# A change to a kernel

A Trainium2 kernel in raw Bass for eight cores. Each change is traced through the code before it is run; then its result is given, and at the end why.

## The inputs

From the reference program:

~~~python
kernel_name = 'mk_sandwich_d1_jaxref_4096_e2ca48'
def setup_inputs(seed: int = 0):
    np.random.seed(seed)
    _w = jnp.asarray
    def _L0_attn_setup():
        import jax, jax.numpy as jnp
        import numpy as np
        H = 4096
        D = H // 4
        key = jax.random.key(seed)
        k1, k2, k3, k4, k5 = jax.random.split(key, 5)
        x = jax.random.normal(k1, (4, 4096, H), dtype=jnp.float32)
        s_in = 1.0 / np.sqrt(H)
        Wqkv = jax.random.normal(k2, (H, 3 * D), dtype=jnp.float32) * s_in
        bqkv = jax.random.normal(k3, (3 * D,), dtype=jnp.float32) * 0.01
        Wo = jax.random.normal(k4, (D, H), dtype=jnp.float32) * (1.0 / np.sqrt(D))
        bo = jax.random.normal(k5, (H,), dtype=jnp.float32) * 0.01
        return {'x': x, 'Wqkv': Wqkv, 'bqkv': bqkv, 'Wo': Wo, 'bo': bo}
    _L0_attn_in = _L0_attn_setup()
    def _L0_ffn_setup():
        import jax, jax.numpy as jnp
        import numpy as np
        HID, INT, LAT, NE, K = (4096, 8192, 2048, 8, 2)
        LN_EPS = 1e-05
        def _layernorm(x, gamma, beta):
            mu = jnp.mean(x, axis=-1, keepdims=True)
            var = jnp.var(x, axis=-1, keepdims=True)
            return (x - mu) * jax.lax.rsqrt(var + LN_EPS) * gamma + beta
        key = jax.random.key(seed)
        ks = jax.random.split(key, 8)
        s = lambda d: 1.0 / np.sqrt(d)
        return {'hidden_states': jax.random.normal(ks[0], (4, 2048, HID), jnp.float32), 'gate_w': jax.random.normal(ks[1], (HID, NE), jnp.float32) * s(HID), 'up_w': jax.random.normal(ks[2], (HID, INT), jnp.float32) * s(HID), 'down_w': jax.random.normal(ks[3], (INT, HID), jnp.float32) * s(INT), 'fc1_w': jax.random.normal(ks[4], (HID, LAT), jnp.float32) * s(HID), 'fc2_w': jax.random.normal(ks[5], (LAT, HID), jnp.float32) * s(LAT), 'expert_w': jax.random.normal(ks[6], (LAT, LAT), jnp.float32), 'ln_gamma': jnp.ones((HID,), jnp.float32), 'ln_beta': jnp.zeros((HID,), jnp.float32)}
    _L0_ffn_in = _L0_ffn_setup()
    _d = {
        "L0_attn_x": _L0_attn_in["x"],
        "L0_attn_Wqkv": _L0_attn_in["Wqkv"],
        "L0_attn_bqkv": _L0_attn_in["bqkv"],
        "L0_attn_Wo": _L0_attn_in["Wo"],
        "L0_attn_bo": _L0_attn_in["bo"],
        "L0_ffn_gate_w": _L0_ffn_in["gate_w"],
        "L0_ffn_up_w": _L0_ffn_in["up_w"],
        "L0_ffn_down_w": _L0_ffn_in["down_w"],
        "L0_ffn_fc1_w": _L0_ffn_in["fc1_w"],
        "L0_ffn_fc2_w": _L0_ffn_in["fc2_w"],
        "L0_ffn_expert_w": _L0_ffn_in["expert_w"],
        "L0_ffn_ln_gamma": _L0_ffn_in["ln_gamma"],
        "L0_ffn_ln_beta": _L0_ffn_in["ln_beta"],
    }
    _x0 = _d["L0_attn_x"]
    _d["L0_attn_x"] = jax.random.normal(jax.random.fold_in(jax.random.key(seed), 1), (4, 2048, 4096), dtype=_x0.dtype)
    del _x0
    return _d
~~~

## The kernel

This version passes the check below. Parts that the changes do not touch are left out, as marked.

~~~python
import contextlib
import numpy as np
import ml_dtypes
import concourse.bass as bass
import concourse.mybir as mybir
F32 = mybir.dt.float32
BF16 = mybir.dt.bfloat16
AF = mybir.ActivationFunctionType
ALU = mybir.AluOpType
AX = mybir.AxisListType
B, S, H = 4, 2048, 4096
TOK = 1024
D = 1024
EPS = 1e-5
INT = 8192
LAT = 2048
NE = 8
KB = 1024
DGE = 4096
BASE = 4224
bf16 = ml_dtypes.bfloat16
XORD = (2, 3, 0, 1)
def o_koth(dc, b):
    if dc < 4:
        return 4 * (b - 2) + dc
    return 2 * dc + (b - 2)
def o_voth(j, b, tc):
    return 16 + 8 * j + 4 * (b - 2) + tc
def o_q(dc, b):
    return 48 + 2 * dc + b
def o_kown(dc, b):
    return 64 + 2 * dc + b
def o_vown(j, b, tc):
    return 80 + 8 * j + 4 * b + tc
def is_v(o):
    return 16 <= o < 48 or o >= 80
def n_kq(o):
    if o < 16:
        return o + 1
    if o < 48:
        return 16
    return 16 + o - 47 if o < 80 else 48
def n_v(o):
    if o < 48:
        return o - 15
    return 32 if o < 80 else 32 + o - 79
def f_fc1(lc, h):
    return lc + 2 * h if lc < 2 else 2 * lc + h
RING = (192, 176, 184, 200, 64)
F_EX, F_UA, F_UB = 32, 64, 128
T_EX, T_UA, T_DA, T_UB, T_DB, T_END = 16, 24, 56, 104, 136, 160
def ring_slot(n):
    if n == 0:
        return 0
    if n < 3:
        return 4 + n
    if n >= T_DB:
        return (n - T_DB) % 4
    return (n - 2) % 5
def prev_tile(n):
    return max(m for m in range(n) if ring_slot(m) == ring_slot(n))
def ring_count(n):
    return 16 * sum(1 for m in range(n + 1) if ring_slot(m) == ring_slot(n))
def build_program():
    nc = bass.Bass("TRN2", target_bir_lowering=False, dynamic_dma_scratch_size=DGE)
    def din(name, shape, dt=F32):
        return nc.dram_tensor(name, shape, dt, kind="ExternalInput")
    xb = din("xb", [4, 128, 32, 512])
    xn = din("xn", [8, 128, H])
    Wq = din("Wq", [8, 128, 32, 128])
    Wk = din("Wk", [8, 128, 32, 128])
    Wv = din("Wv", [8, 128, 16, 256])
    Wo = din("Wo", [8, 128, 8, 512])
    Wf1 = din("Wf1", [16, 128, 32, 128])
    Wex = din("Wex", [8, 128, 2, 16, 128])
    Wup = din("Wup", [64, 128, 32, 128])
    Wf2 = din("Wf2", [8, 2, 128, 8, 512])
    WdA = din("WdA", [8, 4, 128, 8, 512])
    WdB = din("WdB", [8, 2, 128, 8, 512])
    WdB2 = din("WdB2", [8, 128, 6, 512])
    WdC = din("WdC", [10, 128, H])
    Wg = din("Wg", [128, 32, NE])
    cst = din("cst", [128, 17])
    bo_d = din("bo_d", [1, H])
    gam_d = din("gam_d", [1, H])
    bet_d = din("bet_d", [1, H])
    ones_bf = din("ones_bf", [128, 128], BF16)
    ident_bf = din("ident_bf", [128, 128], BF16)
    ident_f = din("ident_f", [128, 128])
    ones_f = din("ones_f", [128, 128])
    out_d = nc.dram_tensor("out", [8, 128, H], F32, kind="ExternalOutput")
    y_d = nc.dram_tensor("y_d", [8, 128, H], F32, kind="Internal")
    pa_d = nc.dram_tensor("pa_d", [8, 128, H], F32, kind="Internal")
    pb_d = nc.dram_tensor("pb_d", [8, 128, H], F32, kind="Internal")
    es = contextlib.ExitStack()
    def at(name, shape, dt, off):
        return nc.alloc_sbuf_tensor_at(name, shape, dt, offset=BASE + int(off))
    Ko = at("Ko", [128, 8, TOK], BF16, 0)
    Vo = at("Vo", [128, 8, D], BF16, 16 * KB)
    Kn = at("Kn", [128, 8, TOK], BF16, 32 * KB)
    Vn = at("Vn", [128, 8, D], BF16, 48 * KB)
    qb = at("qb", [128, 8, TOK], BF16, 64 * KB)
    XOFF = {2: 80, 3: 112, 0: 144, 1: 176}
    xc = {b: at(f"xc{b}", [128, 32, 512], BF16, XOFF[b] * KB) for b in range(4)}
    w1 = [at(f"w1_{s}", [128, 4096], BF16, (32 + 8 * s) * KB) for s in range(5)]
    wa = [at(f"wa_{s}", [128, 4096], BF16, (80 + 8 * s) * KB) for s in range(4)]
    m_rep = at("m_rep", [128, 512], F32, 72 * KB)
    t_rep = at("t_rep", [128, 512], F32, 74 * KB)
    sq = [at(f"sq{s}", [128, 2, 512], BF16, (76 + 2 * s) * KB) for s in range(2)]
    qst = [at(f"qst{s}", [128, 512], F32, (112 + 2 * s) * KB) for s in range(2)]
    PT = [at(f"PT{h}", [128, 16, 512], BF16, (144 + 16 * h) * KB) for h in range(2)]
    Pb = [at(f"Pb{s}", [128, 2048], BF16, (176 + 4 * s) * KB) for s in range(2)]
    ao = [at(f"ao{h}", [128, 8, 512], BF16, (192 + 8 * h) * KB) for h in range(2)]
    wo = [at(f"wo{f}", [128, 8, 512], BF16, ((112 + 8 * f) if f < 4 else (80 + 8 * (f - 4))) * KB)
          for f in range(8)]
    xs = [at(f"xs{s}", [128, H], F32, (144 + 16 * s) * KB) for s in range(2)]
    bo_rep = at("bo_rep", [128, H], F32, 176 * KB)
    ob = [at(f"ob{s}", [128, H], BF16, (64 + 8 * s) * KB) for s in range(2)]
    hid = [at(f"hid{h}", [128, 32, 512], BF16, 32 * h * KB) for h in range(2)]
    wf = [at(f"wf{s}", [128, 4096], BF16, RING[s] * KB) for s in range(5)]
    wf += [at(f"wf{5 + s}", [128, 4096], BF16, (144 + 8 * s) * KB) for s in range(2)]
    lat = at("lat", [128, 16, TOK], BF16, 80 * KB)
    moe = at("moe", [128, 16, TOK], BF16, 144 * KB)
    hb = at("hb", [128, 32, TOK], BF16, 80 * KB)
    sta = [at(f"sta{s}", [128, 512], F32, (72 + 2 * s) * KB) for s in range(4)]
    stb = [at(f"stb{s}", [128, 512], F32, (64 + 2 * s) * KB) for s in range(8)]
    wc = [at(f"wc{k}", [128, H], BF16, (8 * k if k < 6 else 144 + 8 * (k - 6)) * KB) for k in range(10)]
    pt = [at(f"pt{s}", [128, H], F32, o * KB) for s, o in enumerate((80, 96, 64))]
    gam = at("gam", [128, H], F32, 176 * KB)
    bet = at("bet", [128, H], F32, 192 * KB)
    yb = at("yb", [128, H], F32, 48 * KB)
    junk2 = [at(f"junk2_{k}", [128, 2048], BF16, (112 + 8 * k) * KB) for k in range(2)]
    MISC = 208 * KB
    r_rep = [at(f"r_rep{b}", [128, 512], F32, MISC + 2 * KB * b) for b in range(4)]
    s_rep = at("s_rep", [128, TOK], F32, MISC)
    rl = [at(f"rl{s}", [128, 512], BF16, MISC + 4 * KB + KB * s) for s in range(2)]
    junk = [at(f"junk{k}", [128, 1024], BF16, MISC + (4 + 2 * k) * KB) for k in range(2)]
    mo = [MISC + 8 * KB]
    def small(name, shape, dt=F32):
        n = int(np.prod(shape[1:])) * (4 if dt == F32 else 2)
        o = mo[0]
        mo[0] += (n + 31) // 32 * 32
        return at(name, shape, dt, o)
    onb = small("onb", [128, 128], BF16)
    idb = small("idb", [128, 128], BF16)
    idf = small("idf", [128, 128])
    gw = small("gw", [128, 32, NE], BF16)
    cs = small("cs", [128, 17])
    rcol = small("rcol", [128, 16])
    mx4 = small("mx4", [128, 2, 4])
    nmx = small("nmx", [128, 2])
    ncol = small("ncol", [128, 2])
    rsum = small("rsum", [128, 2])
    rrec = small("rrec", [128, 2])
    so = small("so", [128, 8, 8])
    so2 = small("so2", [128, 8, 4])
    ysum = small("ysum", [128, 8, 2])
    vyq = small("vyq", [128, 8, 4])
    c1 = small("c1", [128, 8, 10])
    cy = small("cy", [128, 8])
    epse = small("epse", [128, 8])
    vy = small("vy", [128, 8])
    mx8 = small("mx8", [128, 8, 8])
    scol = small("scol", [128, 8])
    sv1 = at("sv1", [128, 8, 8], F32, 117 * KB)
    sv2 = at("sv2", [128, 8, 4], F32, 117 * KB + 256)
    zs1 = at("zs1", [128, 8, 2], F32, 117 * KB + 384)
    zs2 = at("zs2", [128, 8, 2], F32, 117 * KB + 448)
    onf = small("onf", [128, 128])
    c2 = at("c2", [128, 8, 16], F32, 116 * KB)
    assert BASE + mo[0] <= nc.sbuf_usable_end, mo[0]
    bqc, bvc, epsc = cs[:, 0:8], cs[:, 8:16], cs[:, 16:17]
    psp = es.enter_context(nc.psum_tensor("psp", [128, 8, 512], F32))
    def psb(bank):
        return psp[:, bank].bitcast(BF16).rearrange("p (a b) -> p a b", b=128)
    def sem(name):
        return es.enter_context(nc.semaphore(name))
    s_cst, s_gw = sem("s_cst"), sem("s_gw")
    x_ld = [sem(f"x_ld{b}") for b in range(4)]
    x2_ld = [sem(f"x2_ld{p}") for p in range(4)]
    w1_ld = [sem(f"w1_ld{s}") for s in range(5)]
    wa_ld = [sem(f"wa_ld{s}") for s in range(4)]
    wo_ld = [sem(f"wo_ld{f}") for f in range(8)]
    wf_ld = [sem(f"wf_ld{s}") for s in range(7)]
    wc_ld = sem("wc_ld")
    sq_rdy, sq_use, st_sum, st_var, st_sd = (sem(n) for n in ("sq_rdy", "sq_use", "st_sum", "st_var", "st_sd"))
    xc_rdy, r_rdy, rc_mm, rc_cp = (sem(n) for n in ("xc_rdy", "r_rdy", "rc_mm", "rc_cp"))
    qkv_mm, kq_ev, q_b, v_ev = (sem(n) for n in ("qkv_mm", "kq_ev", "q_b", "v_ev"))
    s_mm, s_max, p_exp, p_nrm, t_mm, pt_ev, pv_mm, pv_ev = (
        sem(n) for n in ("s_mm", "s_max", "p_exp", "p_nrm", "t_mm", "pt_ev", "pv_mm", "pv_ev"))
    bo_ld = sem("bo_ld")
    xs_ld = [sem(f"xs_ld{s}") for s in range(2)]
    y_st = [sem(f"y_st{s}") for s in range(2)]
    o_mm, o_ev, o_sq, o_var, o_sd, yh, h_bias, h_tok, vy_sq, ht_mm, ht_ev = (
        sem(n) for n in ("o_mm", "o_ev", "o_sq", "o_var", "o_sd", "yh", "h_bias", "h_tok", "vy_sq", "ht_mm", "ht_ev"))
    f_mm, lat_ev, moe_ev, rl_ev, h_ev = (sem(n) for n in ("f_mm", "lat_ev", "moe_ev", "rl_ev", "h_ev"))
    g_mm, g_top, sr_mm, sr_cp = (sem(n) for n in ("g_mm", "g_top", "sr_mm", "sr_cp"))
    wt_used, dn_mm, pa_ev, pb_ev, vv_ev = (sem(n) for n in ("wt_used", "dn_mm", "pa_ev", "pb_ev", "vv_ev"))
    pa_st = [sem(f"pa_st{s}") for s in range(4)]
    pa_ld = [sem(f"pa_ld{s}") for s in range(8)]
    pb_st = [sem(f"pb_st{s}") for s in range(8)]
    pt_ld = [sem(f"pt_ld{s}") for s in range(3)]
    g_ld, b_ld, yb_ld = sem("g_ld"), sem("b_ld"), sem("yb_ld")
    v_sq, v_var, v_sd, z_rdy, z_sq, z_var, z_sd, z_c, w_rdy, o_add = (
        sem(n) for n in ("v_sq", "v_var", "v_sd", "z_rdy", "z_sq", "z_var", "z_sd", "z_c", "w_rdy", "o_add"))
    o_st = [sem(f"o_st{s}") for s in range(3)]
    s_onf, sq_add, own_sum, own_mm = (sem(n) for n in ("s_onf", "sq_add", "own_sum", "own_mm"))
    def tokens(tc):
        return slice((tc % 4) * 128, (tc % 4) * 128 + 128)
    def pool(g):
        def load_x(b, p):
            return g.dma_start(xc[b][:, 8 * p:8 * p + 8], xb[b, :, 8 * p:8 * p + 8])
        def load_w1(n):
            if n >= 5:
                m = n - 5
                last = o_koth(m, 3) if m < 8 else o_voth((m - 8) // 2, 3, 3)
                g.wait_ge(qkv_mm, last + 1)
            src = Wk[n].rearrange("p a b -> p (a b)") if n < 8 else Wv[n - 8].rearrange("p a b -> p (a b)")
            g.dma_start(w1[n % 5][:], src).then_inc(w1_ld[n % 5], 16)
        for p in range(4):
            load_x(2, p).then_inc(x2_ld[p], 16)
        g.dma_start(gw[:], Wg[:]).then_inc(s_gw, 16)
        for n in range(4):
            load_w1(n)
        for p in range(4):
            load_x(3, p).then_inc(x_ld[3], 16)
        load_w1(4)
        load_w1(5)
        for p in range(4):
            load_x(0, p).then_inc(x_ld[0], 16)
        for n in range(6, 10):
            load_w1(n)
        for p in range(4):
            load_x(1, p).then_inc(x_ld[1], 16)
        for n in range(10, 16):
            load_w1(n)
        for n in range(8):
            s = (1, 2, 3, 0)[n % 4]
            if n < 4:
                m = (11, 12, 13, 15)[n]
                g.wait_ge(qkv_mm, o_voth((m - 8) // 2, 3, 3) + 1)
            else:
                g.wait_ge(qkv_mm, o_q(n - 4, 1) + 1)
            g.dma_start(w1[s][:], Wq[n].rearrange("p a b -> p (a b)")).then_inc(w1_ld[s], 16)
        for n in range(16):
            if n == 0:
                g.wait_ge(qkv_mm, o_voth(3, 2, 3) + 1)
            if n == 4:
                g.wait_ge(q_b, 16)
                for f in range(4):
                    g.dma_start(wo[f][:], Wo[f]).then_inc(wo_ld[f], 16)
            if n >= 4:
                m = n - 4
                g.wait_ge(qkv_mm, (o_kown(m, 1) if m < 8 else o_vown((m - 8) // 2, 1, 3)) + 1)
            src = Wk[n].rearrange("p a b -> p (a b)") if n < 8 else Wv[n - 8].rearrange("p a b -> p (a b)")
            g.dma_start(wa[n % 4][:], src).then_inc(wa_ld[n % 4], 16)
        for f in range(4, 8):
            g.wait_ge(qkv_mm, o_vown(2 + (f - 4) // 2, 1, 3) + 1)
            g.dma_start(wo[f][:], Wo[f]).then_inc(wo_ld[f], 16)
        def free_slot(n):
            if n == 0:
                g.wait_ge(o_mm, 32)
            elif n < 3:
                g.wait_ge(y_st[0], 64)
                g.wait_ge(vy_sq, 28)
            elif n < 5:
                g.wait_ge(o_ev, 64)
            elif n == 5:
                g.wait_ge(o_mm, 64)
            elif n == 6:
                g.wait_ge(ht_mm, 28)
            else:
                m = prev_tile(n)
                if m < T_EX:
                    g.wait_ge(f_mm, f_fc1(m, 1) + 1)
                elif m < T_UA:
                    g.wait_ge(f_mm, F_EX + 4 * (m - T_EX) + 4)
                elif m < T_DA:
                    g.wait_ge(f_mm, F_UA + 2 * (m - T_UA) + 2)
                elif m < T_UB:
                    fb, t = divmod(m - T_DA, 6)
                    if t < 5:
                        g.wait_ge(wt_used, 5 * fb + t + 1)
                    else:
                        g.wait_ge(dn_mm, 8 * fb + 8)
                elif m < T_DB:
                    g.wait_ge(f_mm, F_UB + 2 * (m - T_UB) + 2)
                else:
                    fb, t = divmod(m - T_DB, 3)
                    if t < 2:
                        g.wait_ge(wt_used, 40 + 2 * fb + t + 1)
                    else:
                        g.wait_ge(dn_mm, 64 + 8 * fb + 8)
        for n in range(T_END):
            free_slot(n)
            s = ring_slot(n)
            dst = wf[s][:]
            if n < T_EX:
                src = Wf1[n].rearrange("p a b -> p (a b)")
            elif n < T_UA:
                src = Wex[n - T_EX].rearrange("p a b c -> p (a b c)")
            elif n < T_DA:
                src = Wup[n - T_UA].rearrange("p a b -> p (a b)")
            elif n < T_UB:
                fb, t = divmod(n - T_DA, 6)
                src = (Wf2[fb, t] if t < 2 else WdA[fb, t - 2]).rearrange("p a b -> p (a b)")
            elif n < T_DB:
                src = Wup[32 + n - T_UB].rearrange("p a b -> p (a b)")
            else:
                fb, t = divmod(n - T_DB, 3)
                src = (WdB[fb, t] if t < 2 else WdB2[fb]).rearrange("p a b -> p (a b)")
                if t == 2:
                    dst = wf[s][:, 0:3072]
            g.dma_start(dst, src).then_inc(wf_ld[s], 16)
            if n < T_DB and n >= T_UB and (n - T_UB) % 6 == 5 and n < T_UB + 24:
                k = 6 + (n - T_UB) // 6
                g.wait_ge(dn_mm, 64)
                g.dma_start(wc[k][:], WdC[k]).then_inc(wc_ld, 16)
            if n >= T_DB and (n - T_DB) % 3 == 2 and 1 <= (n - T_DB) // 3 <= 6:
                k = (n - T_DB) // 3 - 1
                g.wait_ge(f_mm, F_UB + 64)
                g.dma_start(wc[k][:], WdC[k]).then_inc(wc_ld, 16)
    def pe(t):
        def bank_of(o):
            if o >= 4:
                if is_v(o - 4):
                    t.wait_ge(v_ev, n_v(o - 4))
                else:
                    t.wait_ge(kq_ev, n_kq(o - 4))
            return 4 + o % 4
        def kq_group(o, w, x, first_bi=None):
            bank = bank_of(o)
            for c in range(32):
                if first_bi is not None and c % 4 == 0:
                    t.wait_ge(xc_rdy, 8 * first_bi + c // 4 + 1)
                mm = t.matmul(psp[:, bank], w[:, 128 * c:128 * c + 128], x[:, c],
                              start=(c == 0), stop=(c == 31))
            mm.then_inc(qkv_mm, 1)
        def v_group(o, wlo, whi, x, tc):
            bank = bank_of(o)
            for c in range(32):
                w = wlo if c < 16 else whi
                cc = c % 16
                mm = t.matmul(psp[:, bank, 0:256], x[:, c, 128 * tc:128 * tc + 128],
                              w[:, 256 * cc:256 * cc + 256], start=(c == 0), stop=(c == 31))
            mm.then_inc(qkv_mm, 1)
        def stats(bi, b):
            if bi > 0:
                t.wait_ge(st_var, bi)
                t.wait_ge(x_ld[b], 64)
            for p in range(4):
                if bi == 0:
                    t.wait_ge(x2_ld[p], 16)
                for c in range(8 * p, 8 * p + 8):
                    mm = t.matmul(psp[:, 0], onb[:], xc[b][:, c], start=(c == 0), stop=(c == 31))
                if p == 3:
                    mm.then_inc(st_sum, 1)
                for e in range(4 * p, 4 * p + 4):
                    t.wait_ge(sq_rdy, 16 * bi + e + 1)
                    t.matmul(psp[:, 1], onb[:], sq[e % 2][:, 0], start=(e == 0), stop=False)
                    t.matmul(psp[:, 1], onb[:], sq[e % 2][:, 1], start=False,
                             stop=(e == 15)).then_inc(sq_use, 1)
        def own_stats(bi):
            t.wait_ge(st_var, bi)
            t.wait_ge(own_sum, bi - 1)
            t.matmul(psp[:, 0], onf[:], m_rep[:], start=True, stop=True)
            t.matmul(psp[:, 1], onf[:], t_rep[:], start=True, stop=True).then_inc(own_mm, 1)
        def r_columns(blocks, n_rdy):
            t.wait_ge(r_rdy, n_rdy)
            for k, b in enumerate(blocks):
                for q in range(4):
                    mm = t.matmul(psp[:, 2, 4 * k + q:4 * k + q + 1], r_rep[b][0:1, 128 * q:128 * q + 128],
                                  idf[0:1, 0:1], start=True, stop=True)
            mm.then_inc(rc_mm, 1)
        t.wait_ge(s_cst, 64)
        stats(0, 2)
        for dc in range(4):
            t.wait_ge(w1_ld[dc], 16)
            kq_group(o_koth(dc, 2), w1[dc], xc[2], 0 if dc == 0 else None)
        stats(1, 3)
        for dc in range(4):
# ... lines 382 to 388 left out
        for j in range(4):
# ... lines 390 to 392 left out
            for b in (2, 3):
                for tc in range(4):
                    v_group(o_voth(j, b, tc), w1[n0 % 5], w1[n1 % 5], xc[b], tc)
                if j == 0 and b == 3:
                    own_stats(2)
                if j == 3 and b == 2:
                    own_stats(3)
        for dc in range(8):
# ... lines 401 to 418 left out
        def scores(i):
# ... lines 420 to 428 left out
            for n, kg in enumerate((2, 3, 0, 1)):
                if i >= 2 and n == 2:
                    t.wait_ge(pt_ev, 2 * (i - 1))
                keys = (Kn if kg < 2 else Ko)
# ... lines 433 to 437 left out
        def transposes(i):
            base = 4 * (i % 2)
            t.wait_ge(p_nrm, i + 1)
            for g2 in range(2):
                dst = psb(base + g2)
                for j in range(8):
                    kc = 8 * g2 + j
                    mm = t.transpose(dst[:, j], Pb[i % 2][:, 128 * kc:128 * kc + 128], idb[:])
                mm.then_inc(t_mm, 1)
        def pv(h):
            for dc in range(8):
                n = 8 * h + dc
                if n >= 4:
                    t.wait_ge(pv_ev, n - 3)
                for kc in range(16):
                    src = Vn[:, kc] if kc < 8 else Vo[:, kc - 8]
                    mm = t.matmul(psp[:, n % 4], src[:, 128 * dc:128 * dc + 128], PT[h][:, kc],
                                  start=(kc == 0), stop=(kc == 15))
                mm.then_inc(pv_mm, 1)
# ... lines 457 to 480 left out
        def hid_t(i):
            for p in range(4):
                n = 4 * i + p
                t.wait_ge(h_tok, n + 1)
                if n >= 2:
                    t.wait_ge(ht_ev, n - 1)
                dst = psb(6 + n % 2)
                for j in range(8):
                    c = 8 * p + j
                    mm = t.transpose(dst[:, j], ob[i % 2][:, 128 * c:128 * c + 128], idb[:])
                mm.then_inc(ht_mm, 1)
# ... lines 492 to 495 left out
        def fgroup(f, w, nk, x, h):
            for c in range(nk):
                mm = t.matmul(psp[:, f % 4], w[:, 128 * c:128 * c + 128],
                              x[:, c] if nk == 32 else x[:, c, 512 * h:512 * h + 512],
                              start=(c == 0), stop=(c == nk - 1))
            mm.then_inc(f_mm, 1)
        def wait_tile(n):
            t.wait_ge(wf_ld[ring_slot(n)], ring_count(n))
        def fc1(lc, h):
            f = f_fc1(lc, h)
            if f < 4:
                t.wait_ge(o_ev, 64)
            else:
                t.wait_ge(lat_ev, f - 3)
            wait_tile(lc)
            fgroup(f, wf[ring_slot(lc)], 32, hid[h], h)
# ... lines 512 to 535 left out
        for mc in range(16):
            n = T_EX + mc // 2
            wait_tile(n)
            for h in range(2):
                f = F_EX + 2 * mc + h
                if mc == 0 and h == 0:
                    t.wait_ge(lat_ev, 32)
                if f >= F_EX + 4:
                    t.wait_ge(moe_ev, f - F_EX - 3)
                fgroup(f, wf[ring_slot(n)][:, 2048 * (mc % 2):2048 * (mc % 2) + 2048], 16, lat, h)
        def up(half):
            f0 = F_UA if half == 0 else F_UB
            for ic in range(32):
                n = (T_UA if half == 0 else T_UB) + ic
# ... lines 550 to 561 left out
        def down_tile(n, kcs, tile_k0, is_start, is_stop, free):
            wait_tile(n)
            w = wf[ring_slot(n)]
            for tc in range(8):
                if is_start:
                    free(tc)
                for k, (src, c) in enumerate(kcs):
                    mm = t.matmul(psp[:, tc], src[:, c, 128 * tc:128 * tc + 128],
                                  w[:, 512 * k:512 * k + 512],
                                  start=(is_start and k == 0), stop=(is_stop and k == len(kcs) - 1))
                if is_stop:
                    mm.then_inc(dn_mm, 1)
# ... lines 574 to 577 left out
        for fb in range(8):
            def free_a(tc):
                if fb == 0:
                    if tc < 4:
                        t.wait_ge(rl_ev, 61 + tc)
                    elif tc == 4:
                        t.wait_ge(g_top, 1)
                    else:
                        t.wait_ge(sr_cp, 1)
                else:
                    t.wait_ge(pa_ev, 8 * (fb - 1) + tc + 1)
# ... lines 589 to 593 left out
        for fb in range(8):
            def free_b(tc):
                if fb == 0:
                    if tc < 4:
                        t.wait_ge(rl_ev, 125 + tc)
                    else:
                        t.wait_ge(pa_ev, 57 + tc)
                else:
                    t.wait_ge(pb_ev, 8 * (fb - 1) + tc + 1)
            for q in range(3):
                kcs = [(hb, 8 * q + k) for k in range(8 if q < 2 else 6)]
                down_tile(T_DB + 3 * fb + q, kcs, 0, q == 0, q == 2, free_b)
        t.wait_ge(wc_ld, 160)
        for tc in range(8):
            for fb in range(8):
                if tc == 0:
                    t.wait_ge(pb_ev, 57 + fb)
                else:
                    t.wait_ge(vv_ev, 8 * (tc - 1) + fb + 1)
# ... lines 613 to 616 left out
    def dve(v):
# ... lines 618 to 633 left out
        def kq_evict(o, dst, b):
            v.wait_ge(qkv_mm, o + 1)
            v.tensor_mul(dst, psp[:, 4 + o % 4], r_rep[b][:]).then_inc(kq_ev, 1)
        def own_sums(b, u):
            v.wait_ge(x_ld[b], 64)
            v.wait_ge(r_rdy, 2 + b)
            f = slice(256 * u, 256 * u + 256)
            v.reduce_sum(m_rep[:, f], xc[b][:, :, f].rearrange("p c t -> p t c"), axis=AX.X)
# ... lines 642 to 708 left out
        def row_max(i):
            base = 4 * (i % 2)
            for n, kg in enumerate((2, 3, 0, 1)):
                v.wait_ge(s_mm, 4 * i + n + 1)
                v.reduce_max(mx4[:, i % 2, kg:kg + 1], psp[:, base + kg], axis=AX.X)
            v.drain()
            v.reduce_max(nmx[:, i % 2:i % 2 + 1], mx4[:, i % 2], axis=AX.X, negate=True)
            v.drain()
            if i >= 2:
                v.wait_ge(p_exp, i - 1)
            v.tensor_scalar_mul(ncol[:, i % 2:i % 2 + 1], nmx[:, i % 2:i % 2 + 1], 1.0 / 32.0).then_inc(s_max, 1)
        def normalise(i):
            s = i % 2
            v.wait_ge(p_exp, i + 1)
            v.reciprocal(rrec[:, s:s + 1], rsum[:, s:s + 1])
            v.drain()
            v.tensor_scalar_mul(Pb[s][:], Pb[s][:], rrec[:, s:s + 1]).then_inc(p_nrm, 1)
        def pt_evict(i):
            base = 4 * (i % 2)
            for g2 in range(2):
                v.wait_ge(t_mm, 2 * i + g2 + 1)
                v.tensor_copy(PT[i // 4][:, 8 * g2:8 * g2 + 8, tokens(i)], psb(base + g2)).then_inc(pt_ev, 1)
# ... lines 731 to 737 left out
        def o_evict(i):
            if i >= 2:
                v.wait_ge(ht_mm, 4 * (i - 1))
            for f in range(8):
                g = 8 * i + f
                v.wait_ge(o_mm, g + 1)
                v.scalar_tensor_tensor(ob[i % 2][:, 512 * f:512 * f + 512], psp[:, g % 6], 1.0,
                                       bo_rep[:, 512 * f:512 * f + 512], ALU.mult, ALU.add,
                                       accum_out=so[:, i, f:f + 1]).then_inc(o_ev, 1)
        def ht_evict(i):
            for p in range(4):
                n = 4 * i + p
                v.wait_ge(ht_mm, n + 1)
                v.tensor_copy(hid[i // 4][:, 8 * p:8 * p + 8, tokens(i)], psb(6 + n % 2)).then_inc(ht_ev, 1)
        def col(i, k):
            return c1[:, i, k:k + 1]
        def y_row(i):
# ... lines 755 to 759 left out
            v.tensor_scalar_mul(col(i, 2), col(i, 0), 1.0 / H)
            v.drain()
            v.tensor_mul(col(i, 3), col(i, 2), col(i, 2))
            v.drain()
            v.scalar_tensor_tensor(col(i, 4), col(i, 1), 1.0 / H, col(i, 3),
                                   ALU.mult, ALU.subtract).then_inc(o_var, 1)
            v.wait_ge(o_sd, i + 1)
            v.reciprocal(col(i, 6), col(i, 5))
            v.drain()
            v.wait_ge(xs_ld[i % 2], 16 * (i // 2 + 1))
            for u in range(2):
                f = slice(2048 * u, 2048 * u + 2048)
                v.scalar_tensor_tensor(xs[i % 2][:, f], ob[i % 2][:, f], col(i, 6), xs[i % 2][:, f],
                                       ALU.mult, ALU.add, accum_out=ysum[:, i, u:u + 1]).then_inc(yh, 1)
            v.scalar_tensor_tensor(cy[:, i:i + 1], col(i, 2), -1.0, col(i, 6), ALU.mult, ALU.mult)
            v.wait_ge(yh, 2 * i + 2)
            v.reduce_sum(col(i, 7), ysum[:, i], axis=AX.X)
            v.drain()
            v.tensor_scalar_mul(col(i, 8), col(i, 7), -1.0 / H).then_inc(h_bias, 1)
        v.wait_ge(bo_ld, 16)
        for i in range(8):
            o_evict(i)
            if i > 0:
                ht_evict(i - 1)
            y_row(i)
        ht_evict(7)
        v.wait_ge(vy_sq, 32)
        v.reduce_sum(vy[:], vyq[:], axis=AX.X)
        v.drain()
        v.tensor_scalar(vy[:], vy[:], 1.0 / H, EPS, ALU.mult, ALU.add)
        v.drain()
        v.scalar_tensor_tensor(epse[:], vy[:], EPS, vy[:], ALU.mult, ALU.mult)
        v.wait_ge(g_mm, 1)
        for tc in range(8):
            v.max(mx8[:, tc], psp[:, 4, 8 * tc:8 * tc + 8])
        v.drain()
        v.tensor_add(scol[:].unsqueeze(2), mx8[:, :, 0:1], mx8[:, :, 1:2]).then_inc(g_top, 1)
        v.wait_ge(sr_mm, 1)
        v.tensor_copy(s_rep[:].rearrange("p (a b) -> p a b", b=512), psp[:, 5:7]).then_inc(sr_cp, 1)
        v.wait_ge(sr_cp, 1)
        v.wait_ge(y_st[0], 64)
        v.wait_ge(y_st[1], 64)
        for mc in range(16):
            for h in range(2):
                f = F_EX + 2 * mc + h
                v.wait_ge(f_mm, f + 1)
                v.tensor_mul(moe[:, mc, 512 * h:512 * h + 512], psp[:, f % 4],
                             s_rep[:, 512 * h:512 * h + 512]).then_inc(moe_ev, 1)
        def h_square(half):
            for e in range(64):
                n = 64 * half + e
                v.wait_ge(rl_ev, n + 1)
                v.tensor_mul(hb[:, e // 2, 512 * (e % 2):512 * (e % 2) + 512],
                             rl[n % 2][:], rl[n % 2][:]).then_inc(h_ev, 1)
        h_square(0)
        h_square(1)
        for fb in range(8):
            for tc in range(8):
                v.wait_ge(pa_ld[tc], 16 * (fb + 1))
                v.wait_ge(dn_mm, 64 + 8 * fb + tc + 1)
                v.tensor_add(stb[tc][:], psp[:, tc], stb[tc][:]).then_inc(pb_ev, 1)
        def e(i, k):
            return c2[:, i, k:k + 1]
        def v_evict(i, fbs):
            v.wait_ge(pt_ld[i % 3], 16 * (i // 3 + 1))
            for fb in fbs:
                f = slice(512 * fb, 512 * fb + 512)
                v.wait_ge(dn_mm, 128 + 8 * i + fb + 1)
                v.scalar_tensor_tensor(pt[i % 3][:, f], psp[:, fb], 1.0, pt[i % 3][:, f], ALU.mult, ALU.add,
                                       accum_out=sv1[:, i, fb:fb + 1]).then_inc(vv_ev, 1)
        def z_row(i):
            v.wait_ge(vv_ev, 8 * i + 8)
            v.reduce_sum(e(i, 0), sv1[:, i], axis=AX.X)
            v.wait_ge(v_sq, 4 * i + 4)
            v.reduce_sum(e(i, 1), sv2[:, i], axis=AX.X)
            v.drain()
            v.tensor_scalar_mul(e(i, 2), e(i, 0), 1.0 / H)
            v.drain()
            v.tensor_mul(e(i, 3), e(i, 2), e(i, 2))
            v.drain()
            v.scalar_tensor_tensor(e(i, 4), e(i, 1), 1.0 / H, e(i, 3),
                                   ALU.mult, ALU.subtract).then_inc(v_var, 1)
            if i == 0:
                v.wait_ge(g_ld, 16)
                v.wait_ge(b_ld, 16)
            for u in range(2):
                f = slice(2048 * u, 2048 * u + 2048)
                v.scalar_tensor_tensor(pt[i % 3][:, f], pt[i % 3][:, f], e(i, 2), gam[:, f],
                                       ALU.subtract, ALU.mult)
            v.wait_ge(v_sd, i + 1)
            v.reciprocal(e(i, 6), e(i, 5))
            v.drain()
            for u in range(2):
                f = slice(2048 * u, 2048 * u + 2048)
                v.scalar_tensor_tensor(pt[i % 3][:, f], pt[i % 3][:, f], e(i, 6), bet[:, f],
                                       ALU.mult, ALU.add, accum_out=zs1[:, i, u:u + 1]).then_inc(z_rdy, 1)
        def z_stats(i):
            v.wait_ge(z_rdy, 2 * i + 2)
            v.reduce_sum(e(i, 7), zs1[:, i], axis=AX.X)
            v.wait_ge(z_sq, 2 * i + 2)
            v.reduce_sum(e(i, 8), zs2[:, i], axis=AX.X)
            v.drain()
            v.tensor_scalar_mul(e(i, 9), e(i, 7), 1.0 / H)
            v.drain()
            v.tensor_mul(e(i, 10), e(i, 9), e(i, 9))
            v.drain()
            v.scalar_tensor_tensor(e(i, 11), e(i, 8), 1.0 / H, e(i, 10),
                                   ALU.mult, ALU.subtract).then_inc(z_var, 1)
            v.wait_ge(z_sd, i + 1)
            v.reciprocal(e(i, 13), e(i, 12))
            v.drain()
            v.scalar_tensor_tensor(e(i, 14), e(i, 9), -1.0, e(i, 13), ALU.mult, ALU.mult)
            v.drain()
            v.tensor_add(e(i, 15), e(i, 14), cy[:, i:i + 1]).then_inc(z_c, 1)
        def add_y(i):
            v.wait_ge(yb_ld, 16 * (i + 1))
            for u in range(2):
                f = slice(2048 * u, 2048 * u + 2048)
                v.wait_ge(w_rdy, 2 * i + u + 1)
                v.tensor_add(pt[i % 3][:, f], pt[i % 3][:, f], yb[:, f]).then_inc(o_add, 1)
        for i in range(9):
            if i > 0:
# ... lines 882 to 892 left out
    def act(s):
        def stats(bi, b):
            for k in range(16):
                n = 16 * bi + k
                if bi == 0:
                    s.wait_ge(x2_ld[k // 4], 16)
                elif k == 0:
                    s.wait_ge(x_ld[b], 64)
                if n >= 2:
                    s.wait_ge(sq_use, n - 1)
                s.activation(sq[k % 2][:], xc[b][:, 2 * k:2 * k + 2], AF.Square).then_inc(sq_rdy, 1)
            s.wait_ge(st_var, bi + 1)
            s.activation(t_rep[:], t_rep[:], AF.Sqrt, bias=epsc).then_inc(st_sd, 1)
        def v_evict(o, dst, k):
            s.wait_ge(qkv_mm, o + 1)
            s.activation(dst, psp[:, 4 + o % 4, 0:256], AF.Identity, scale=rcol[:, k:k + 1]).then_inc(v_ev, 1)
# ... lines 909 to 912 left out
        def own_square(b, k):
            if k == 0:
                s.wait_ge(x_ld[b], 64)
                if b == 0:
                    s.wait_ge(sq_use, 32)
                else:
                    s.wait_ge(own_sum, 1)
            elif k >= 2:
                s.wait_ge(sq_add, 15 * b + k - 1)
            s.activation(sq[k % 2][:], xc[b][:, 2 * k:2 * k + 2], AF.Square).then_inc(sq_rdy, 1)
        def own_sd(b):
            s.wait_ge(st_var, 3 + b)
            s.activation(t_rep[:], t_rep[:], AF.Sqrt, bias=epsc).then_inc(st_sd, 1)
# ... lines 926 to 928 left out
        for j in range(4):
            for b in (2, 3):
                for tc in range(4):
                    v_evict(o_voth(j, b, tc), Vo[:, 4 * (b - 2) + tc, 256 * j:256 * j + 256], 4 * (b - 2) + tc)
                    if j == 1 and b == 2 and tc == 0:
                        own_sd(0)
                    if j == 2:
# ... lines 936 to 950 left out
        def softmax_exp(i):
            base, k = 4 * (i % 2), i % 2
            s.wait_ge(s_max, i + 1)
            if i >= 2:
                s.wait_ge(t_mm, 2 * (i - 1))
            s.activation(Pb[k][:].rearrange("p (a b) -> p a b", b=512), psp[:, base:base + 4], AF.Exp,
                         bias=ncol[:, k:k + 1], scale=1.0 / 32.0,
                         accum_out=rsum[:, k:k + 1]).then_inc(p_exp, 1)
        def pv_evict(h):
            for dc in range(8):
                n = 8 * h + dc
                s.wait_ge(pv_mm, n + 1)
                s.activation(ao[h][:, dc], psp[:, n % 4], AF.Identity, bias=bvc[:, dc:dc + 1]).then_inc(pv_ev, 1)
# ... lines 964 to 968 left out
        for i in range(8):
            for p in range(4):
                s.wait_ge(o_ev, 8 * i + 2 * p + 2)
                if p >= 2:
                    s.wait_ge(o_sq, 4 * i + p - 1)
                elif i > 0:
                    s.wait_ge(vy_sq, 4 * i + p - 1)
                s.activation(junk[p % 2][:], ob[i % 2][:, 1024 * p:1024 * p + 1024], AF.Square,
# ... lines 977 to 990 left out
        def lat_evict(f, lc, h):
            s.wait_ge(f_mm, f + 1)
            s.activation(lat[:, lc, 512 * h:512 * h + 512], psp[:, f % 4], AF.Copy).then_inc(lat_ev, 1)
        for h in range(2):
# ... lines 995 to 999 left out
        def relu(half):
            f0 = F_UA if half == 0 else F_UB
            for e in range(64):
                n = 64 * half + e
                s.wait_ge(f_mm, f0 + e + 1)
                if n >= 2:
                    s.wait_ge(h_ev, n - 1)
                s.activation(rl[n % 2][:], psp[:, (f0 + e) % 4], AF.Relu).then_inc(rl_ev, 1)
        relu(0)
        for fb in range(8):
            for tc in range(8):
                n = 8 * fb + tc
                s.wait_ge(dn_mm, n + 1)
                if n >= 4:
                    s.wait_ge(pa_st[n % 4], 16 * (n // 4))
                s.activation(sta[n % 4][:], psp[:, tc], AF.Copy).then_inc(pa_ev, 1)
        relu(1)
        for i in range(9):
            if i > 0:
                s.wait_ge(v_var, i)
                s.activation(c2[:, i - 1, 5:6], c2[:, i - 1, 4:5], AF.Sqrt, bias=epse[:, i - 1:i]).then_inc(v_sd, 1)
                for u in range(2):
                    f = slice(2048 * u, 2048 * u + 2048)
                    s.wait_ge(z_rdy, 2 * (i - 1) + u + 1)
                    s.activation(junk2[u][:], pt[(i - 1) % 3][:, f], AF.Square,
                                 accum_out=zs2[:, i - 1, u:u + 1]).then_inc(z_sq, 1)
                s.wait_ge(z_var, i)
                s.activation(c2[:, i - 1, 12:13], c2[:, i - 1, 11:12], AF.Sqrt, bias=epsc).then_inc(z_sd, 1)
                s.wait_ge(z_c, i)
                for u in range(2):
                    f = slice(2048 * u, 2048 * u + 2048)
                    s.activation(pt[(i - 1) % 3][:, f], pt[(i - 1) % 3][:, f], AF.Identity,
                                 scale=c2[:, i - 1, 13:14], bias=c2[:, i - 1, 15:16]).then_inc(w_rdy, 1)
            if i < 8:
                for p in range(4):
                    f = slice(1024 * p, 1024 * p + 1024)
                    s.wait_ge(vv_ev, 8 * i + 2 * p + 2)
                    s.activation(junk2[p // 2][:, 1024 * (p % 2):1024 * (p % 2) + 1024], pt[i % 3][:, f], AF.Square,
                                 accum_out=sv2[:, i, p:p + 1]).then_inc(v_sq, 1)
    def sp(y):
        y.dma_start(onb[:], ones_bf[:]).then_inc(s_cst, 16)
        y.dma_start(idb[:], ident_bf[:]).then_inc(s_cst, 16)
        y.dma_start(idf[:], ident_f[:]).then_inc(s_cst, 16)
        y.dma_start(cs[:], cst[:]).then_inc(s_cst, 16)
        y.dma_start(onf[:], ones_f[:]).then_inc(s_onf, 16)
        y.wait_ge(t_mm, 16)
        y.dma_start(bo_rep[:], bo_d[0:1, :].broadcast_to([128, H])).then_inc(bo_ld, 16)
        for i in range(2):
            y.wait_ge(pv_mm, 8 * i + 8)
            y.dma_start(xs[i][:], xn[i]).then_inc(xs_ld[i], 16)
        for i in range(8):
            y.wait_ge(yh, 2 * i + 2)
            y.dma_start(y_d[i], xs[i % 2][:]).then_inc(y_st[i % 2], 16)
            if i < 6:
                y.wait_ge(y_st[i % 2], 16 * (i // 2 + 1))
                y.wait_ge(vy_sq, 4 * i + 4)
                y.dma_start(xs[i % 2][:], xn[i + 2]).then_inc(xs_ld[i % 2], 16)
        for fb in range(8):
            for tc in range(8):
                n = 8 * fb + tc
                y.wait_ge(pa_ev, n + 1)
                y.dma_start(pa_d[tc, :, 512 * fb:512 * fb + 512], sta[n % 4][:]).then_inc(pa_st[n % 4], 16)
        def load_pa(fb, tc):
            if fb > 0:
                y.wait_ge(pb_st[tc], 16 * fb)
            y.dma_start(stb[tc][:], pa_d[tc, :, 512 * fb:512 * fb + 512]).then_inc(pa_ld[tc], 16)
        for s in range(4):
            y.wait_ge(pa_st[s], 256)
        y.wait_ge(f_mm, F_UB + 64)
        for tc in range(8):
            load_pa(0, tc)
        for fb in range(8):
            for tc in range(8):
                y.wait_ge(pb_ev, 8 * fb + tc + 1)
                y.dma_start(pb_d[tc, :, 512 * fb:512 * fb + 512], stb[tc][:]).then_inc(pb_st[tc], 16)
                if fb < 7 and tc >= 2:
                    load_pa(fb + 1, tc - 2)
            if fb < 7:
                load_pa(fb + 1, 6)
                load_pa(fb + 1, 7)
        def load_pt(i):
            y.wait_ge(pb_st[i], 128)
            y.dma_start(pt[i % 3][:], pb_d[i]).then_inc(pt_ld[i % 3], 16)
        def load_y(i):
            y.dma_start(yb[:], y_d[i]).then_inc(yb_ld, 16)
        y.wait_ge(dn_mm, 128)
        load_pt(0)
        y.dma_start(gam[:], gam_d[0:1, :].broadcast_to([128, H])).then_inc(g_ld, 16)
        y.dma_start(bet[:], bet_d[0:1, :].broadcast_to([128, H])).then_inc(b_ld, 16)
        load_pt(1)
        for s in range(2):
            y.wait_ge(y_st[s], 64)
        for tc in range(8):
            y.wait_ge(pb_st[tc], 128)
        load_y(0)
        load_pt(2)
        for i in range(8):
            for u in range(2):
                f = slice(2048 * u, 2048 * u + 2048)
                y.wait_ge(o_add, 2 * i + u + 1)
                y.dma_start(out_d[i, :, f], pt[i % 3][:, f]).then_inc(o_st[i % 3], 16)
            if i < 7:
                load_y(i + 1)
            if i < 5:
                y.wait_ge(o_st[i % 3], 32 * (i // 3 + 1))
                load_pt(i + 3)
        for s in range(3):
            y.wait_ge(o_st[s], 32 * (3 if s < 2 else 2))
    with nc.Block() as blk:
        blk.gpsimd(pool)
        blk.tensor(pe)
        blk.vector(dve)
        blk.scalar(act)
        blk.sync(sp)
    es.close()
    return nc
_TW_CACHE = {}
def _tile(W, nk, n):
    W = np.asarray(W)
    K, N = W.shape
    return np.ascontiguousarray(
        W.reshape(K // (128 * nk), nk, 128, N // n, n).transpose(3, 0, 2, 1, 4))
def _tiled_weights(inp):
    key = id(inp["L0_attn_Wqkv"])
    if key in _TW_CACHE:
        return _TW_CACHE[key]
    wqkv = np.asarray(inp["L0_attn_Wqkv"])
    dn = np.asarray(inp["L0_ffn_down_w"])
    ex = _tile(inp["L0_ffn_expert_w"], 16, 128)[:, 0]
    tw = {
        "Wq": _tile(wqkv[:, 0:D], 32, 128)[:, 0],
        "Wk": _tile(wqkv[:, D:2 * D], 32, 128)[:, 0],
        "Wv": _tile(wqkv[:, 2 * D:3 * D], 16, 256).reshape(8, 128, 16, 256),
        "Wo": _tile(inp["L0_attn_Wo"], 8, 512)[:, 0],
        "Wf1": _tile(inp["L0_ffn_fc1_w"], 32, 128)[:, 0],
        "Wex": np.ascontiguousarray(ex.reshape(8, 2, 128, 16, 128).transpose(0, 2, 1, 3, 4)),
        "Wup": _tile(inp["L0_ffn_up_w"], 32, 128)[:, 0],
        "Wf2": _tile(inp["L0_ffn_fc2_w"], 8, 512),
        "WdA": _tile(dn[0:4096], 8, 512),
        "WdB": _tile(dn[4096:6144], 8, 512),
        "WdB2": _tile(dn[6144:6912], 6, 512)[:, 0],
# ... lines 1141 to 1170 left out
_PROG_CACHE = {}
# ... lines 1172 to 1194 left out
~~~

## The check

Each version is built for the chip and then run in the instruction-level simulator with its race detector on. The run must end, and the outputs must be finite and agree with the reference within bounds. A version can fail by a data race, a semaphore race, a deadlock, NaN or inf, wrong values, a read of memory that it has not written, or a refusal by the build. The simulator fills memory that was never written with NaN and refuses most reads of bytes that still belong to an earlier tile. The race detector takes semaphore waits and drains, with what follows from them, as order. Queue order serves between TensorE's matmuls and transposes, except in the row-tile case below; on another engine it does not order a compute instruction's write after an earlier compute instruction's read, whatever the distance. It also counts as data races, when nothing orders them, two engines on one PSUM bank and 32-partition quadrant, reads included; two matmuls from different row tiles of one tiling mode into one bank and quadrant; and two Pool instructions in which different Q7 cores both read or both write the same 16 partitions, the cores being counted from each operand's start partition. A wait on an engine's compute instruction covers its earlier compute instructions. Most reads of SBUF or PSUM bytes last written under another tensor's name are refused, padding included.

## Change 1, to the kernel above

~~~diff
--- before.py
+++ after.py
@@ -91,7 +91,6 @@
     out_d = nc.dram_tensor("out", [8, 128, H], F32, kind="ExternalOutput")
     y_d = nc.dram_tensor("y_d", [8, 128, H], F32, kind="Internal")
     pa_d = nc.dram_tensor("pa_d", [8, 128, H], F32, kind="Internal")
-    pb_d = nc.dram_tensor("pb_d", [8, 128, H], F32, kind="Internal")
     es = contextlib.ExitStack()
     def at(name, shape, dt, off):
         return nc.alloc_sbuf_tensor_at(name, shape, dt, offset=BASE + int(off))
@@ -197,7 +196,6 @@
     g_mm, g_top, sr_mm, sr_cp = (sem(n) for n in ("g_mm", "g_top", "sr_mm", "sr_cp"))
     wt_used, dn_mm, pa_ev, pb_ev, vv_ev = (sem(n) for n in ("wt_used", "dn_mm", "pa_ev", "pb_ev", "vv_ev"))
     pa_st = [sem(f"pa_st{s}") for s in range(4)]
-    pa_ld = [sem(f"pa_ld{s}") for s in range(8)]
     pb_st = [sem(f"pb_st{s}") for s in range(8)]
     pt_ld = [sem(f"pt_ld{s}") for s in range(3)]
     g_ld, b_ld, yb_ld = sem("g_ld"), sem("b_ld"), sem("yb_ld")
@@ -291,6 +289,13 @@
                         g.wait_ge(wt_used, 40 + 2 * fb + t + 1)
                     else:
                         g.wait_ge(dn_mm, 64 + 8 * fb + 8)
+        def add_partials(fb):
+            for tc in range(8):
+                if fb == 0 and tc < 4:
+                    g.wait_ge(pa_st[tc], 256)
+                g.wait_ge(pb_ev, 8 * fb + tc + 1)
+                g.dma_start(pa_d[tc, :, 512 * fb:512 * fb + 512], stb[tc][:],
+                            accum_op=ALU.add).then_inc(pb_st[tc], 16)
         for n in range(T_END):
             free_slot(n)
             s = ring_slot(n)
@@ -320,6 +325,9 @@
                 k = (n - T_DB) // 3 - 1
                 g.wait_ge(f_mm, F_UB + 64)
                 g.dma_start(wc[k][:], WdC[k]).then_inc(wc_ld, 16)
+            if n >= T_DB + 5 and (n - T_DB) % 3 == 2:
+                add_partials((n - T_DB) // 3 - 1)
+        add_partials(7)
     def pe(t):
         def bank_of(o):
             if o >= 4:
@@ -815,9 +823,10 @@
         h_square(1)
         for fb in range(8):
             for tc in range(8):
-                v.wait_ge(pa_ld[tc], 16 * (fb + 1))
+                if fb > 0:
+                    v.wait_ge(pb_st[tc], 16 * fb)
                 v.wait_ge(dn_mm, 64 + 8 * fb + tc + 1)
-                v.tensor_add(stb[tc][:], psp[:, tc], stb[tc][:]).then_inc(pb_ev, 1)
+                v.tensor_copy(stb[tc][:], psp[:, tc]).then_inc(pb_ev, 1)
         def e(i, k):
             return c2[:, i, k:k + 1]
         def v_evict(i, fbs):
@@ -1059,27 +1068,9 @@
                 n = 8 * fb + tc
                 y.wait_ge(pa_ev, n + 1)
                 y.dma_start(pa_d[tc, :, 512 * fb:512 * fb + 512], sta[n % 4][:]).then_inc(pa_st[n % 4], 16)
-        def load_pa(fb, tc):
-            if fb > 0:
-                y.wait_ge(pb_st[tc], 16 * fb)
-            y.dma_start(stb[tc][:], pa_d[tc, :, 512 * fb:512 * fb + 512]).then_inc(pa_ld[tc], 16)
-        for s in range(4):
-            y.wait_ge(pa_st[s], 256)
-        y.wait_ge(f_mm, F_UB + 64)
-        for tc in range(8):
-            load_pa(0, tc)
-        for fb in range(8):
-            for tc in range(8):
-                y.wait_ge(pb_ev, 8 * fb + tc + 1)
-                y.dma_start(pb_d[tc, :, 512 * fb:512 * fb + 512], stb[tc][:]).then_inc(pb_st[tc], 16)
-                if fb < 7 and tc >= 2:
-                    load_pa(fb + 1, tc - 2)
-            if fb < 7:
-                load_pa(fb + 1, 6)
-                load_pa(fb + 1, 7)
         def load_pt(i):
             y.wait_ge(pb_st[i], 128)
-            y.dma_start(pt[i % 3][:], pb_d[i]).then_inc(pt_ld[i % 3], 16)
+            y.dma_start(pt[i % 3][:], pa_d[i]).then_inc(pt_ld[i % 3], 16)
         def load_y(i):
             y.dma_start(yb[:], y_d[i]).then_inc(yb_ld, 16)
         y.wait_ge(dn_mm, 128)
~~~

### Trace

1. Hunks in order.
   - `pb_d` (DRAM, [8,128,4096] F32) is removed.
   - The eight `pa_ld` semaphores are removed.
   - The Pool queue gains `add_partials(fb)`: waits on `pa_st[0..3]` and `pb_ev`, then DMAs from `stb[tc]` into `pa_d` with `accum_op=ALU.add`, incrementing `pb_st[tc]`.
   - In the tile loop, calls follow n = T_DB+5, +8, ... +23; a last `add_partials(7)` comes after the loop.
   - DVE's second-half loop waits on `pb_st[tc]` for fb > 0 in place of `pa_ld[tc]`, and copies PSUM bank tc into `stb[tc]` instead of adding to it.
   - SP loses `load_pa`, the four `pa_st` waits, the `f_mm` wait, the stores to `pb_d` and the reloads. `load_pt` now reads `pa_d[i]`.

2. `pb_d` and `pa_ld`: is a use left over? The printed users were `load_pa`, the `pb_d` store, `load_pt` and the DVE wait. All are removed or redirected. No printed name dangles.

3. Is the new DMA legal? It is issued from Pool, SBUF to DRAM, F32 to F32. The Trainium skill's DMA page allows accumulation only on the software path from GpSimd, which is the queue used. Each call covers [128,512] on both sides. It also warns that an accumulate beside another access to the same bytes loses data unless the earlier DMA's semaphore is awaited, so the base stores need checking.
   - `pa_d[tc, :, 512*fb...]` is stored by SP from `sta[n % 4]`, n = 8fb+tc, on `pa_st[tc % 4]`. Each slot gets 16 stores, so its total is 256.
   - At fb = 0, tc = 0 Pool waits for `pa_st[0]` 256, which covers every base store for tc 0 and 4. By tc = 3 all four slots have been awaited, before tc 4..7 accumulate.
   - Each (tc, fb) block is accumulated once, and the blocks are disjoint. The base bytes are therefore landed and complete.

4. Can Pool's new waits form a cycle? First trip: after n = 141, `add_partials(0)` needs `pb_ev` 1..8, hence `dn_mm` 65..72, which need tiles 136..138, already issued. Tile 141 itself has `prev_tile` 137, freed by `wt_used` in block 0.
   - Middle trip: after n = 150 (block 4's last tile), `add_partials(3)` needs `pb_ev` 25..32. DVE at fb = 3 needs `pb_st[tc]` 48, from `add_partials(2)`, issued after n = 147. Before that, the loads through 150 need a slot from tile 146, block 3's t = 1; PE starts block 3 after `pb_ev` 17..24, whose DVE trip needs `add_partials(1)`, issued after n = 144.
   - Last trip: n = 159 leads to `add_partials(6)`, then `add_partials(7)`, needing `pb_ev` 57..64 and `pb_st` 112. Both are available. `wc` loads precede the call and depend on none of it. No cycle appears.

5. Are increments of one `pb_st[tc]` ordered? The DMA for fb+1 waits for `pb_ev` 8(fb+1)+tc+1, and DVE produces that only after `pb_st[tc]` ≥ 16(fb+1). So at most one DMA per semaphore is in flight, and the value 16·fb has one meaning. The same wait protects `stb[tc]` from being overwritten while DMA fb still reads it, for fb = 1..7.

6. The `load_pt` side: `pb_st[i]` 128 means all eight accumulates into `pa_d[i]` landed, so the row is finished. `pt[2]` occupies 64..80 KB, the `stb` bytes; SP waits for all eight `pb_st` at 128 before `load_pt(2)`. `pt[0]` and `pt[1]` come after `dn_mm` 128. That side holds.

7. The first trip, fb = 0, has no `pb_st` wait. What occupied those bytes before? `stb[s]` starts at (64+2s) KB, 2 KB each:
   - `stb[0..3]` are 64..72 KB, the bytes of ring slot 4 (`RING[4]` = 64).
   - `stb[4..7]` are 72..80 KB, exactly `sta[0..3]` at (72+2s) KB.

   For ring slot 4, the last tile before T_DB is n = 131 ((131-2)%5 = 4), an up tile of the second half. PE reads it before the T_DB groups; `dn_mm` 65 covers PE's earlier instructions, and PE had waited on that tile's load. So `stb[0..3]` are safe despite the lost `f_mm` wait.

8. `stb[4..7]` against `sta[0..3]`: is ACT's last write ordered? n = 60..63 raise `pa_ev` to 64. `free_b` for tc 4..7 waits `t.wait_ge(pa_ev, 57 + tc)`, i.e. 61..64, and DVE then waits `dn_mm` 69..72. The writes of `sta` precede DVE's writes to the same bytes.

9. Is the DMA read of `sta` also ordered? SP does `y.wait_ge(pa_ev, n + 1)` then stores `sta[n % 4]` with `.then_inc(pa_st[n % 4], 16)`. For n = 60 the source is `sta[0]`, and completion takes `pa_st[0]` from 240 to 256. On `pa_st[0]`, the DMA's completion is seen only by a wait for 256. List the waiters:
   - ACT waits `16 * (n // 4)`, at most 240 at n = 60..63; it writes no later `sta`.
   - SP's `for s in range(4): y.wait_ge(pa_st[s], 256)` is removed. Formerly it preceded `load_pa`, whose `pa_ld` DVE awaited, which closed exactly this.
   - Pool's new wait for 256 is in `add_partials(0)`, after n = 141.

10. Could Pool's wait reach DVE's first trip indirectly? DVE at fb = 0, tc = 4 needs `dn_mm` 69: PE's tc = 4 group of tile 138. PE needs `wf_ld` for tiles 136..138, issued by Pool before n = 141. Nothing Pool does after its `pa_st` wait feeds that. The `pb_st` wait is skipped since `if fb > 0:` is false.
    - Even the Pool chain puts `pb_ev` before the accumulate, after DVE has written. For tc = 4, DVE may proceed while Pool still waits on `pa_st[0]`.
    - PE's waits on `pa_ev` show ACT's evictions, not the DMA's read. Completion of the store n = 60 has no path to `v.tensor_copy(stb[4][:], psp[:, 4])`.
    - Some PE lines around the up and down loops are left out; nothing printed there waits on `pa_st`, and the passing code had the SP wait for this purpose.

11. So the store from 72..74 KB (SP's DMA, n = 60) and DVE's write of `stb[4]` into 72..74 KB are an unordered read and write; likewise n = 61..63 with `stb[5..7]`. The second up half makes the overlap unlikely in time, but elapsed time is not order. Between a DMA and a DVE instruction the detector accepts only semaphores and drains, with what follows from them.

12. Remaining: `tensor_copy` from PSUM to F32 SBUF is a legal DVE form with one PSUM input. Bank tc is released by `pb_ev`, as before. DVE no longer reads `stb`, so no stale name is read there; the accumulate reads `stb[tc]` after `pb_ev`.

13. Weighing: the accumulation, loop and slot reuse from fb = 1 on appear sound, and values would likely be right in practice. The fault is the lost 256 wait ahead of the first writes to `stb[4..7]`, unordered on every schedule. The forecast is a data race on SBUF between the last `sta` stores and DVE's first copies into `stb[4..7]`.

Verdict before the run: it fails with a data race (chance of passing: 7 in 100).

### Result

The version failed with a data race.

~~~text
RaceCondition: Single-core race (core 0)
WRITE(stb4_106) without proper synchronization with prior op READ(sta0_98) that updates pa_st0 to 256, but this WRITE only waited on pa_st0 >= 240. The prior op is SDMA packets on HWDGE queue of SP (qSPDynamicHW) engines 0,1,2,3,4,5,6,7,8,9,10,11,12,13,14,15 (#82 on engine 0).
Prior Instruction I-21263 :  SP DMACopy out=[dt.float32@pa_d_set+2100736:[[4096, 128], [1, 512]]] in=[dt.float32@sta0_98_set:[[512, 128], [1, 512]]] queue=qSPDynamicHW mode=Copy oob_is_err=True cce_op=AluOpType.bypass single_packet=False ant_dge_precooked=True  update:S[pa_st0]+=16
Current Instruction I-19105 : DVE TensorCopy out=[dt.float32@stb4_106_set:[[512, 128], [1, 512]]] in=[dt.float32@psp_set+2048:[[4096, 128], [1, 512]]]  update:S[pb_ev]++1
~~~

## Trying a fix

Steps 8 to 11 found this fault. The DVE write of `stb4` waited only for `pa_st0 >= 240`, while SP's read of `sta0` raises it to 256. DVE's first trip needs the 256 waits for `stb[4..7]`; waiting there leaves `add_partials` unchanged.

~~~diff
--- before.py
+++ after.py
@@ -826,4 +826,6 @@
                 if fb > 0:
                     v.wait_ge(pb_st[tc], 16 * fb)
+                elif tc >= 4:
+                    v.wait_ge(pa_st[tc - 4], 256)
                 v.wait_ge(dn_mm, 64 + 8 * fb + tc + 1)
                 v.tensor_copy(stb[tc][:], psp[:, tc]).then_inc(pb_ev, 1)
~~~

`stb[4..7]` share their bytes with `sta[0..3]` in order, and 256 is the full count of sixteen stores per `pa_st` semaphore, so each first write follows the last read. Those stores need only `pa_ev`, complete before any `pb_ev`, so no cycle arises. The remaining risk is a fault hidden behind this one, in the accumulating DMAs or the `pa_d` rereads; their `pa_st`, `pb_ev` and `pb_st` waits appear sufficient. Chance of passing: 88 in 100.

The patched version passed the check.

The pass confirms that DVE's 256 waits close the reported race, and that nothing behind it fails the check; the patched version was not run on a chip. It cures the fault with no order beyond the missing one, and the accumulation into `pa_d` stays. The first copies into `stb[4..7]` can no longer overlap the last `sta` stores, an overlap that was never safe. The printed code shows no other place to mend.

## Why change 1 failed

The deciding rule, from the check, is that semaphore waits and drains make order. The Trainium skill's DMA page agrees that only the full increment shows completion. Before the change SP waited for the full count before `load_pa`, and DVE waited on `pa_ld`. A chip has the same missing order, and an overlap would spoil `pa_d`; the long second up half makes one unlikely (not run).

The trace in hindsight. The forecast was right. Step 9 decided it: it listed the waiters on `pa_st` and found the 256 wait gone from DVE's path. Step 10 then showed that Pool's new wait comes too late to help. Recounted, one index is off: step 5's `fb = 1..7` counts DVE's waiting trips, and the DMA reads that those waits protect are 0..6; DMA 7's read is covered by SP's wait for `pb_st` 128 (step 6). The message's offset 2100736 = 4·128·4096 + 7·512 is n = 60. The pass of the patched version, with only DVE's wait added, settles, for the check, the doubts of steps 3 to 6 about accumulation, cycles and `pb_st`. Step 4 (`wt_used`) and step 7 (the load wait in `up`) lean on left-out lines; step 10 says that some are left out.

To carry over. When a change removes a load that carried a wait on a DMA's completion, list every buffer sharing those bytes and check that the new first writer still waits, itself or through another engine, for the last DMA's full count; an eviction count from the engine that filled the buffer does not show that the DMA has read it.
